# Attention schedule rework: relative-value matmuls, output stages, score-table prefetch and sync queue order, with a shorter layernorm chain and fewer clears

A Trainium2 kernel in raw Bass, reviewed for correctness before it was run.

## The reference

~~~python
import numpy as np
import jax
import jax.numpy as jnp
def _softmax(x, axis=-1):
    return jax.nn.softmax(x, axis=axis)
def _gelu(x):
    return jax.nn.gelu(x, approximate=True)
def _silu(x):
    return jax.nn.silu(x)
def _sigmoid(x):
    return jax.nn.sigmoid(x)
def _layernorm(x, axis=-1, eps=1e-05):
    m = jnp.mean(x, axis=axis, keepdims=True)
    v = jnp.var(x, axis=axis, keepdims=True)
    return (x - m) / jnp.sqrt(v + eps)
def _scatter_add(tgt, idx, src, axis=0):
    return tgt.at[idx].add(src)
def _segment_sum(src, seg, n):
    return jax.ops.segment_sum(src, seg, n)
kernel_name = 'mk_seq_preln_d1_jaxref_r8_ed78f1'
def setup_inputs(seed: int=0):
    np.random.seed(seed)
    _w = jnp.asarray
    def _L0_attn_setup():
        import jax, jax.numpy as jnp
        import numpy as np
        N_HEAD = 16
        key = jax.random.key(seed)
        ks = jax.random.split(key, 5)
        B, T, C = (4, 128, 128)
        d = C // N_HEAD
        x = jax.random.normal(ks[0], (B, T, C), dtype=jnp.float32)
        w_attn = jax.random.normal(ks[1], (C, 3 * C), dtype=jnp.float32) * 0.02
        w_proj = jax.random.normal(ks[2], (C, C), dtype=jnp.float32) * 0.02
        embk = 0.02 * jax.random.normal(ks[3], (T, d), dtype=jnp.float32)
        embv = 0.02 * jax.random.normal(ks[4], (T, d), dtype=jnp.float32)
        return {'x': x, 'w_attn': w_attn, 'w_proj': w_proj, 'embk': embk, 'embv': embv}
    _L0_attn_in = _L0_attn_setup()
    def _L0_ffn_setup():
        import jax, jax.numpy as jnp
        import numpy as np
        DIM = 128
        INTER = 128
        N_EXPERTS = 8
        TOPK = 2
        N_SHARED = 2
        key = jax.random.key(seed)
        ks = jax.random.split(key, 10)
        s = 0.02
        return {'x': jax.random.normal(ks[0], (4, 256, DIM), dtype=jnp.float32), 'gate_w': jax.random.normal(ks[1], (N_EXPERTS, DIM), dtype=jnp.float32) * s, 'gate_bias': jax.random.normal(ks[2], (N_EXPERTS,), dtype=jnp.float32) * s, 'w1': jax.random.normal(ks[3], (N_EXPERTS, INTER, DIM), dtype=jnp.float32) * s, 'w3': jax.random.normal(ks[4], (N_EXPERTS, INTER, DIM), dtype=jnp.float32) * s, 'w2': jax.random.normal(ks[5], (N_EXPERTS, DIM, INTER), dtype=jnp.float32) * s, 'sw1': jax.random.normal(ks[6], (N_SHARED * INTER, DIM), dtype=jnp.float32) * s, 'sw3': jax.random.normal(ks[7], (N_SHARED * INTER, DIM), dtype=jnp.float32) * s, 'sw2': jax.random.normal(ks[8], (DIM, N_SHARED * INTER), dtype=jnp.float32) * s}
    _L0_ffn_in = _L0_ffn_setup()
    _d = {'L0_attn_x': _L0_attn_in['x'], 'L0_attn_w_attn': _L0_attn_in['w_attn'], 'L0_attn_w_proj': _L0_attn_in['w_proj'], 'L0_attn_embk': _L0_attn_in['embk'], 'L0_attn_embv': _L0_attn_in['embv'], 'L0_ffn_gate_w': _L0_ffn_in['gate_w'], 'L0_ffn_gate_bias': _L0_ffn_in['gate_bias'], 'L0_ffn_w1': _L0_ffn_in['w1'], 'L0_ffn_w3': _L0_ffn_in['w3'], 'L0_ffn_w2': _L0_ffn_in['w2'], 'L0_ffn_sw1': _L0_ffn_in['sw1'], 'L0_ffn_sw3': _L0_ffn_in['sw3'], 'L0_ffn_sw2': _L0_ffn_in['sw2']}
    _x0 = _d['L0_attn_x']
    _d['L0_attn_x'] = jax.random.normal(jax.random.fold_in(jax.random.key(seed), 1), (8, 512, 128), dtype=_x0.dtype)
    del _x0
    return _d
def reference(L0_attn_x, L0_attn_w_attn, L0_attn_w_proj, L0_attn_embk, L0_attn_embv, L0_ffn_gate_w, L0_ffn_gate_bias, L0_ffn_w1, L0_ffn_w3, L0_ffn_w2, L0_ffn_sw1, L0_ffn_sw3, L0_ffn_sw2):
    def _L0_attn_ref(x, w_attn, w_proj, embk, embv):
        import jax, jax.numpy as jnp
        import numpy as np
        N_HEAD = 16
        B, T, C = x.shape
        H = N_HEAD
        d = C // H
        qkv = x @ w_attn
        q, k, v = jnp.split(qkv, 3, axis=2)
        q = q.reshape(B, T, H, d).transpose(0, 2, 1, 3)
        k = k.reshape(B, T, H, d).transpose(0, 2, 1, 3)
        v = v.reshape(B, T, H, d).transpose(0, 2, 1, 3)
        idx = jnp.arange(T)
        rel = jnp.tril(idx[:, None] - idx[None, :])
        rk = embk[rel]
        rv = embv[rel]
        scale = 1.0 / np.sqrt(d).astype(np.float32)
        att = jnp.einsum('bhtd,bhsd->bhts', q, k) * scale + jnp.einsum('bhtd,tsd->bhts', q, rk)
        causal = idx[None, :] <= idx[:, None]
        att = jnp.where(causal[None, None], att, -jnp.inf)
        att = jax.nn.softmax(att, axis=-1)
        y = jnp.einsum('bhts,bhsd->bhtd', att, v) + jnp.einsum('bhts,tsd->bhtd', att, rv)
        y = y.transpose(0, 2, 1, 3).reshape(B, T, C)
        return y @ w_proj
    def _L0_ffn_ref(x, gate_w, gate_bias, w1, w3, w2, sw1, sw3, sw2):
        import jax, jax.numpy as jnp
        import numpy as np
        DIM = 128
        INTER = 128
        N_EXPERTS = 8
        TOPK = 2
        N_SHARED = 2
        shape = x.shape
        xt = x.reshape(-1, shape[-1])
        scores = jax.nn.softmax((xt @ gate_w.T).astype(jnp.float32), axis=-1)
        _, idx = jax.lax.top_k(scores + gate_bias, TOPK)
        weights = jnp.take_along_axis(scores, idx, axis=1).astype(x.dtype)
        y = jnp.zeros_like(xt)
        for e in range(N_EXPERTS):
            gate_e = jnp.sum(jnp.where(idx == e, weights, 0.0), axis=1)
            h = jax.nn.silu(xt @ w1[e].T) * (xt @ w3[e].T)
            y = y + gate_e[:, None] * (h @ w2[e].T)
        z = jax.nn.silu(xt @ sw1.T) * (xt @ sw3.T) @ sw2.T
        return (y + z).reshape(shape)
    x = L0_attn_x
    x = x + _L0_attn_ref(_layernorm(x, axis=-1), L0_attn_w_attn, L0_attn_w_proj, L0_attn_embk, L0_attn_embv)
    x = x + _L0_ffn_ref(_layernorm(x, axis=-1), L0_ffn_gate_w, L0_ffn_gate_bias, L0_ffn_w1, L0_ffn_w3, L0_ffn_w2, L0_ffn_sw1, L0_ffn_sw3, L0_ffn_sw2)
    return x
_drawn_inputs = setup_inputs
def setup_inputs(seed=0):
    import zlib
    import numpy as np
    out = dict(_drawn_inputs(seed))
    spreads = {}
    factors = {'L0_attn_w_attn': 8.0,
     'L0_attn_w_proj': 8.0,
     'L0_attn_embk': 8.0,
     'L0_attn_embv': 8.0,
     'L0_ffn_gate_w': 8.0,
     'L0_ffn_gate_bias': 8.0,
     'L0_ffn_w1': 8.0,
     'L0_ffn_w3': 8.0,
     'L0_ffn_w2': 8.0,
     'L0_ffn_sw1': 6.881,
     'L0_ffn_sw3': 6.836,
     'L0_ffn_sw2': 6.84}
    for name, (base, spread) in spreads.items():
        noise = np.random.default_rng([zlib.crc32(name.encode()), seed]).standard_normal(out[name].shape)
        drawn = base * np.exp(spread * noise) if base else spread * noise
        out[name] = jnp.asarray(drawn.astype(out[name].dtype))
    for name, factor in factors.items():
        out[name] = (out[name] * factor).astype(out[name].dtype)
    return out
~~~

## The kernel before

This version passed the check below.

Parts that the change does not touch are left out, as marked.

~~~python
from contextlib import ExitStack
import numpy as np
import concourse.bass as bass
from concourse import mybir
F32 = mybir.dt.float32
BF16 = mybir.dt.bfloat16
ALU = mybir.AluOpType
ACT = mybir.ActivationFunctionType
AX = mybir.AxisListType
P = 128
B, T, C = 8, 512, 128
H, D = 16, 8
NI = T // P
NREL = 128
TILES = B * NI
SCALE = 1.0 / np.sqrt(np.float32(D))
EPS = 1e-5
BIG = 1e30
GB = 2
G = B // GB
NH = GB * H
QUADS = NH // 4
Q_PART = [0, 0, 1, 1, 2, 0]
K_PART = [0, 1, 0, 1, 0, 2]
NPART = len(Q_PART)
KR = D * NPART
VD = D + 1
E = 8
TOPK = 2
NSH = 2
CH = 512
GI = G * NI
NQ = GI * QUADS
NEAR = 5
RSLOTS = 3
WSLOTS = 8
PROBS = 5
MINS = 32
MISC = 3
HEADS_OF = [4, 2, 1, 1]
UNITS = [(q, w) for q in range(NQ) for w in range(4 // HEADS_OF[q // QUADS % NI])]
NU = len(UNITS)
FIRST = [UNITS.index((q, 0)) for q in range(NQ)] + [NU]
def row(q):
    return q // QUADS % NI
def last(q):
    return FIRST[q + 1] - 1
def heads_before(m):
    return sum(HEADS_OF[row(q)] for q, w in UNITS[:m])
HEADS_BEFORE = [heads_before(m) for m in range(NU + 1)]
def rel_slots():
    at = []
    for q in range(NQ):
        ahead = 4 if row(q) == 0 else 6
        at.append(max(0, q - ahead, *at[-1:]))
    return at
REL_STEP = rel_slots()
READ_STEP = [max(REL_STEP[q] + 1, q - 4) for q in range(NQ)]
RV_AT = (7, 8, 9, 10)
YT_AT = (11, 12)
YB_AT = 14
PJ_AT = 16
SLOTS = NU + PJ_AT + 2
def post(m):
    ops = []
    for e in range(GI):
        n = m - last(QUADS * e + QUADS - 1)
        if n in RV_AT:
            ops.append(("rv", e, RV_AT.index(n)))
        if n in YT_AT:
            ops.append(("yt", e, YT_AT.index(n)))
        if n == YB_AT:
            ops.append(("yb", e))
        if n == PJ_AT:
            ops.append(("pj", e))
    return ops
def av_quad(m):
    if 0 <= m - 5 < NU and last(UNITS[m - 5][0]) == m - 5:
        return UNITS[m - 5][0]
    return None
def misc_plan():
    uses = []
    for m in range(SLOTS):
        for q in range(NQ):
            if m == FIRST[REL_STEP[q]]:
                uses.append((("rel", q), m, m + 1))
        q = av_quad(m)
        if q is not None and q % 4 == 0:
            uses.append((("av", q // 4), m, last(q + 3) + 6))
        for kind, *what in post(m):
            if kind != "rv":
                uses.append(((kind, *what), m, m + 2))
            elif what[1] == 0:
                uses.append((("rv", what[0]), m, m + len(RV_AT) + 1))
    bank, before, free, holder = {}, {}, [0] * MISC, [None] * MISC
    for use, start, end in uses:
        n = min(range(MISC), key=lambda k: (free[k], k))
        assert free[n] <= start + 1
        bank[use] = n
        if holder[n] is not None:
            before[use] = holder[n]
        holder[n], free[n] = use, end
    return bank, before
def on_act(m):
    q, w = UNITS[m]
    return row(q) > 0 and w % 2 == 1
COPIES = {flag: [0] + [sum(on_act(n) == flag for n in range(m + 1)) for m in range(NU)] for flag in (True, False)}
# ... lines 108 to 110 left out
def qkv_part(nc, t, x, w_attn, w_proj, e_k, e_k127, e_k127h, e_v, e_v127, part_of_row, qk_rows, v_dram, w_slots):
    with ExitStack() as ctx:
        sb = lambda name, shape, dt: ctx.enter_context(nc.sbuf_tensor(name, shape, dt))
        sem = lambda name: ctx.enter_context(nc.semaphore(name))
        ps = lambda name, shape: ctx.enter_context(nc.psum_tensor(name, shape, F32))
        GT = GB * NI
# ... lines 117 to 120 left out
        rstd = sb("rstd", [P, TILES], F32)
        xnT = sb("xnT", [P, 2, GT * P], F32)
        parts = sb("parts", [P, 2, 2, 3, GT * P], BF16)
        k32 = sb("k32", [P, 2, GT * P], F32)
        rest = sb("rest", [P, 2, 2, GT * P], F32)
        vg = sb("vg", [P, 2, GT, H, VD], F32)
        ek = sb("ek", [KR, NREL], F32)
        ekr = sb("ekr", [KR, 2, NREL], F32)
        ekp = sb("ekp", [KR, 3, NREL], BF16)
        k127 = sb("k127", [KR, 1], F32)
        k127h = sb("k127h", [P, 1], F32)
        nk127h = sb("nk127h", [P, 1], F32)
        v127 = sb("v127", [P, C], F32)
        rowsel = sb("rowsel", [KR, 3], F32)
        xT_ps = ps("xT_ps", [P, 2, 512])
        q_ps = ps("q_ps", [P, 2, 512])
        k_ps = ps("k_ps", [P, 2, 512])
        v_ps = ps("v_ps", [P, 2, 512])
        w_in = sem("w_in")
        vec_in = sem("vec_in")
        tab_in = sem("tab_in")
        wp_in = sem("wp_in")
        bias_done = sem("bias_done")
        id_done = sem("id_done")
        x_in = [sem(f"x_in{g}") for g in range(G)]
        sum_done = sem("sum_done")
        mean_done = sem("mean_done")
        xc_done = sem("xc_done")
        sq_done = sem("sq_done")
        ssq_done = sem("ssq_done")
        var_done = sem("var_done")
        sd_done = sem("sd_done")
        rstd_done = sem("rstd_done")
        xn_done = sem("xn_done")
        xT_ready = sem("xT_ready")
        xnT_done = sem("xnT_done")
        q_ready = sem("q_ready")
# ... lines 158 to 171 left out
        NOUT = 2 * NPART + 1
        block = ctx.enter_context(nc.Block())
        @block.sync
        def _(sp):
            def load_x(g):
                lot = slice(g * GT, (g + 1) * GT)
                sp.dma_start(xs[:, lot, :], x_tiles[:, lot, :]).then_inc(x_in[g], 16)
            load_x(0)
            sp.dma_start(w_sb[:, :], w_attn).then_inc(w_in, 16)
# ... lines 181 to 189 left out
            for g in range(G):
# ... lines 191 to 199 left out
                if g == 0:
                    sp.wait_ge(mask_done, 4)
                    for n in range(WSLOTS):
                        sp.dma_start(w_slots[n].rearrange("p a c h -> p a (c h)"),
# ... lines 204 to 208 left out
            sp.wait_ge(mask_out, 16 * WSLOTS)
        @block.gpsimd
        def _(pool):
            nc.gpsimd.memset(t["ident"][:, :], 0.0).then_inc(id_done, 1)
            wait(pool, id_done, 1)
            nc.gpsimd.affine_select(out=t["ident"][:, :], in_=t["ident"][:, :], compare_op=ALU.not_equal, fill=1.0,
                                    base=0, pattern=[[-1, P]], channel_multiplier=1).then_inc(id_done, 1)
            nc.gpsimd.memset(vg[:, :, :, :, D:VD], 1.0).then_inc(ones_done, 1)
            nc.gpsimd.memset(t["near"][:, :, :, :, :], 0.0).then_inc(mask_done, 1)
            pool.wait_ge(mask_done, 1)
            for a in range(2):
                nc.gpsimd.affine_select(out=t["near"][:, 0, a, 2 * P:4 * P, :], in_=t["near"][:, 0, a, 2 * P:4 * P, :],
                                        compare_op=ALU.is_ge, fill=BIG, base=P, pattern=[[-1, 2 * P], [0, 2]],
                                        channel_multiplier=1).then_inc(mask_done, 1)
            nc.gpsimd.memset(t["qkb"][:, :, :, :], 0.0).then_inc(mask_done, 1)
            for g in range(G):
                for n in range(2):
                    wait(pool, p2_done, 2 * g + 1 + n)
                    nc.gpsimd.tensor_tensor(parts[:, g % 2, n, 2, :], rest[:, g % 2, n, :], parts[:, g % 2, n, 1, :],
                                            ALU.subtract).then_inc(p3_done, 1)
        @block.tensor
        def _(pe):
            wait(pe, id_done, 2)
            pe.wait_ge(w_in, 16)
            for g in range(G):
# ... lines 234 to 248 left out
                wait(pe, vg_done, g)
                for n in range(GT):
                    ins = nc.tensor.matmul(v_ps[:, n // 4, (n % 4) * P:(n % 4 + 1) * P], xnT[:, g % 2, n * P:(n + 1) * P],
                                           w_sb[:, 2 * C:3 * C], start=True, stop=True)
                ins.then_inc(v_ready, 1)
        @block.scalar
        def _(act):
            def stats(g):
                lot = slice(g * GT, (g + 1) * GT)
                act.wait_ge(xc_done, g + 1)
                wait(act, ssq_done, g)
                nc.scalar.activation(sq[:, :, :], xs[:, lot, :], ACT.Square).then_inc(sq_done, 1)
                act.wait_ge(var_done, g + 1)
                nc.scalar.activation(stat[:, 4, lot], stat[:, 3, lot], ACT.Sqrt).then_inc(sd_done, 1)
            def copy_turned(g):
                h = g % 2
                wait(act, v_ready, g - 1)
                for n in range(2):
                    act.wait_ge(xT_ready, 2 * g + 1 + n)
                    nc.scalar.activation(xnT[:, h, n * 512:(n + 1) * 512], xT_ps[:, n, :], ACT.Copy).then_inc(xnT_done, 1)
            def split(g):
# ... lines 270 to 273 left out
                act.wait_ge(k_ready, 2 * g + 2)
                act.wait_ge(bias_done, 1)
                nc.scalar.activation(k32[:, h, :], k_ps[:, :, :], ACT.Identity, bias=nk127h[:, 0:1],
                                     scale=-float(SCALE)).then_inc(k32_done, 1)
                act.wait_ge(k32_done, g + 1)
                nc.scalar.activation(parts[:, h, 1, 0, :], k32[:, h, :], ACT.Copy).then_inc(p1_done, 1)
# ... lines 280 to 291 left out
        def _(dve):
            def stats(g):
                lot = slice(g * GT, (g + 1) * GT)
                dve.wait_ge(x_in[g], 16)
                nc.vector.tensor_reduce(stat[:, 0, lot], xs[:, lot, :], AX.X, ALU.add).then_inc(sum_done, 1)
                dve.wait_ge(sum_done, g + 1)
                nc.vector.tensor_scalar(stat[:, 1, lot], stat[:, 0, lot], 1.0 / C, None, ALU.mult).then_inc(mean_done, 1)
                dve.wait_ge(mean_done, g + 1)
                nc.vector.tensor_tensor(xs[:, lot, :], xs[:, lot, :],
                                        stat[:, 1, lot].unsqueeze(2).to_broadcast([P, GT, C]),
                                        ALU.subtract).then_inc(xc_done, 1)
                dve.wait_ge(sq_done, g + 1)
                nc.vector.tensor_reduce(stat[:, 2, lot], sq[:, :, :], AX.X, ALU.add).then_inc(ssq_done, 1)
                dve.wait_ge(ssq_done, g + 1)
                nc.vector.tensor_scalar(stat[:, 3, lot], stat[:, 2, lot], 1.0 / C, EPS, ALU.mult,
                                        ALU.add).then_inc(var_done, 1)
                dve.wait_ge(sd_done, g + 1)
                nc.vector.reciprocal(rstd[:, lot], stat[:, 4, lot]).then_inc(rstd_done, 1)
                dve.wait_ge(rstd_done, g + 1)
                dve.wait_ge(xc_done, g + 1)
                nc.vector.tensor_tensor(xs[:, lot, :], xs[:, lot, :],
                                        rstd[:, lot].unsqueeze(2).to_broadcast([P, GT, C]),
                                        ALU.mult).then_inc(xn_done, 1)
            def split(g):
                h = g % 2
                wait(dve, p3_done, 2 * (g - 1))
                dve.wait_ge(p1_done, 2 * g + 1)
                nc.vector.tensor_tensor(rest[:, h, 0, :], q_ps[:, :, :].rearrange("p a n -> p (a n)"),
                                        parts[:, h, 0, 0, :], ALU.subtract).then_inc(rest_done, 1)
                dve.wait_ge(p1_done, 2 * g + 2)
                nc.vector.tensor_tensor(rest[:, h, 1, :], k32[:, h, :], parts[:, h, 1, 0, :],
                                        ALU.subtract).then_inc(rest_done, 1)
                dve.wait_ge(v_ready, g + 1)
                wait(dve, out_done[h], 16 * NOUT * (g // 2))
# ... lines 326 to 333 left out
            def tables():
                dve.wait_ge(tab_in, 16 * 4)
                nc.vector.memset(t["te"][:, :], 0.0).then_inc(tab, 1)
                dve.wait_ge(vec_in, 16 * 2)
                nc.vector.tensor_scalar(ekr[:, 0, :], ek[:, :], -1.0, k127[:, 0:1], ALU.mult, ALU.add).then_inc(tab, 1)
                dve.wait_ge(tab, 2)
                nc.vector.tensor_tensor(t["tv"][:, :, :], t["tv"][:, :, :],
                                        v127[:, 0:D].unsqueeze(1).to_broadcast([P, NREL, D]), ALU.subtract).then_inc(tab, 1)
                nc.vector.tensor_copy(ekp[:, 0, :], ekr[:, 0, :]).then_inc(tab, 1)
                dve.wait_ge(tab, 4)
                nc.vector.tensor_tensor(ekr[:, 1, :], ekr[:, 0, :], ekp[:, 0, :], ALU.subtract).then_inc(tab, 1)
                dve.wait_ge(tab, 5)
                nc.vector.tensor_copy(ekp[:, 1, :], ekr[:, 1, :]).then_inc(tab, 1)
                dve.wait_ge(tab, 6)
                nc.vector.tensor_tensor(ekp[:, 2, :], ekr[:, 1, :], ekp[:, 1, :], ALU.subtract).then_inc(tab, 1)
                dve.wait_ge(tab, 7)
                nc.vector.tensor_scalar(ekr[:, 0, :], ekp[:, 0, :], rowsel[:, 0:1], None, ALU.mult).then_inc(tab, 1)
                dve.wait_ge(tab, 8)
                nc.vector.scalar_tensor_tensor(out=ekr[:, 1, :], in0=ekp[:, 1, :], scalar=rowsel[:, 1:2],
                                               in1=ekr[:, 0, :], op0=ALU.mult, op1=ALU.add).then_inc(tab, 1)
                dve.wait_ge(tab, 9)
                nc.vector.scalar_tensor_tensor(out=t["te"][0:KR, :], in0=ekp[:, 2, :], scalar=rowsel[:, 2:3],
                                               in1=ekr[:, 1, :], op0=ALU.mult, op1=ALU.add).then_inc(tab, 1)
            dve.wait_ge(vec_in, 16 * 2)
            nc.vector.tensor_scalar(nk127h[:, :], k127h[:, :], -1.0, None, ALU.mult).then_inc(bias_done, 1)
            stats(0)
            for g in range(G):
                if g + 1 < G:
                    stats(g + 1)
                else:
                    tables()
                split(g)
def attention_part(nc, t, x, qk_rows, v_dram, w_slots, x1_dram):
    bank_of, before = misc_plan()
    with ExitStack() as ctx:
        sb = lambda name, shape, dt: ctx.enter_context(nc.sbuf_tensor(name, shape, dt))
        ps = lambda name, shape: ctx.enter_context(nc.psum_tensor(name, shape, F32))
        sem = lambda name: ctx.enter_context(nc.semaphore(name))
# ... lines 372 to 384 left out
        yn = sb("yn", [P, GB, C], F32)
        ynT = sb("ynT", [P, GB, P], F32)
        x1 = sb("x1", [P, 2, GB, C], F32)
        qk_ps = ps("qk_ps", [P, 3, 512])
        tp_ps = ps("tp_ps", [P, 2, 512])
        misc_ps = ps("misc_ps", [P, MISC, 512])
        clear_done = sem("clear_done")
        qkb_in = [sem(f"qkb_in{n}") for n in range(QUADS)]
        v_in = [sem(f"v_in{n}") for n in range(2)]
        xr_in = [sem(f"xr_in{n}") for n in range(2)]
        x1_out = [sem(f"x1_out{n}") for n in range(2)]
        w_out = [sem(f"w_out{n}") for n in range(WSLOTS)]
        near_in = [sem(f"near_in{n}") for n in range(NEAR)]
# ... lines 398 to 424 left out
        READ = {
# ... lines 426 to 432 left out
        def take(pe, *use):
            if use in before:
                kind, *what = before[use]
                pe.wait_ge(*READ[kind](*what))
            return misc_ps[:, bank_of[use], :]
        def misc(*use):
            return misc_ps[:, bank_of[use], :]
        with nc.Block() as block:
            @block.sync
            def _(sp):
                def load_qk(g, u):
                    if g:
                        sp.wait_ge(qk_ready, last(GI // G * QUADS * (g - 1) + QUADS * (NI - 1) + u) + 1)
                    b, h = divmod(4 * u, H)
                    src = qk_rows[:, :, h:h + 4, g * GB + b, :, :].rearrange("r d h k t -> (r d) h (k t)")
                    dst = qkb[0:KR, 4 * u:4 * u + 4, :, :].rearrange("p h k t -> p h (k t)")
                    sp.dma_start(dst, src).then_inc(qkb_in[u], 16)
                def load_v(g):
                    if g >= 2:
                        sp.wait_ge(av_done, NI * QUADS * (g - 1))
                    sp.dma_start(vb[:, g % 2, :, :], v_dram[:, g * GB * NI:(g + 1) * GB * NI, :]).then_inc(v_in[g % 2], 16)
                def put_rel(q):
                    k = q % WSLOTS
# ... lines 456 to 460 left out
                    dst = bass.AP(whole.tensor, whole.offset + 2, [[pitch + 2, P], [2 * P * 2, 2], [1, 2 * P]])
                    sp.dma_start(dst, relS[:, q % RSLOTS, :, :, :].rearrange("p a j h -> p a (j h)")).then_inc(w_out[k], 16)
                def get_near(q):
                    k = q % WSLOTS
                    c = P if row(q) == 0 else 0
# ... lines 466 to 471 left out
                def load_residual(e):
                    g, i = divmod(e, NI)
                    wait(sp, x1_done, e - 1)
                    sp.dma_start(xr[:, e % 2, :, :], x_tiles[:, g * GB:(g + 1) * GB, i, :]).then_inc(xr_in[e % 2], 16)
                def store(e):
                    g, i = divmod(e, NI)
                    sp.wait_ge(x1_done, e + 1)
                    sp.dma_start(x1_tiles[:, g * GB:(g + 1) * GB, i, :], x1[:, e % 2, :, :]).then_inc(x1_out[e % 2], 16)
                for u in range(QUADS):
                    load_qk(0, u)
                load_v(0)
                for k in range(NQ + QUADS):
                    g, u = divmod(k - 1 - QUADS * (NI - 1), NI * QUADS)
                    if k > QUADS * (NI - 1) and u < QUADS and g + 1 < G:
                        load_qk(g + 1, u)
                    if k % (NI * QUADS) == 6 and k // (NI * QUADS) + 1 < G:
                        load_v(k // (NI * QUADS) + 1)
                    for q in range(NQ):
                        if READ_STEP[q] == k:
                            get_near(q)
                    for q in range(NQ):
                        if REL_STEP[q] == k:
                            put_rel(q)
                    if k % QUADS == 1 and k < NQ:
                        load_residual(k // QUADS)
                    if k % QUADS == 0 and k >= 2 * QUADS:
                        store(k // QUADS - 2)
                store(GI - 1)
                for n in range(2):
                    sp.wait_ge(x1_out[n], 16 * GI // 2)
            @block.gpsimd
            def _(pool):
                def near_probs(q):
                    e, u = divmod(q, QUADS)
                    i = row(q)
                    wait_copied(pool, last(q))
                    if u == 0 and e >= 2:
                        pool.wait_ge(rv_ready, len(RV_AT) * (e - 1))
                    dst = pcT[:, e % 2, :, 4 * u:4 * u + 4].rearrange("p t h -> p h t")
                    if i == 0:
                        nc.gpsimd.tensor_copy(dst, pT[:, q % 2, :, 0:P]).then_inc(pc_done, 1)
                        return
                    near_q = q - QUADS * (e // NI + 1)
                    wait(pool, pc_done, q)
                    nc.gpsimd.affine_select(out=ptmp[:, :, :], in_=pT[:, q % 2, :, (i - 1) * P:i * P],
                                            compare_op=ALU.is_gt, fill=0.0, base=0, pattern=[[0, 4], [-1, P]],
                                            channel_multiplier=1).then_inc(ptmp_done, 1)
                    pool.wait_ge(ptmp_done, near_q + 1)
                    nc.gpsimd.tensor_tensor(dst, ptmp[:, :, :], pT[:, q % 2, :, i * P:(i + 1) * P],
                                            ALU.add).then_inc(pc_done, 1)
                for q in range(NQ):
                    near_probs(q)
            @block.tensor
            def _(pe):
                def rel(q):
                    e, u = divmod(q, QUADS)
                    i = row(q)
                    if i == 0:
                        pe.wait_ge(qkb_in[u], 16 * (e // NI + 1))
                    bank = take(pe, "rel", q)
                    for h in range(4):
# ... lines 533 to 556 left out
                def av(q):
# ... lines 558 to 564 left out
                    bank = misc("av", q // 4)
                    wait_copied(pe, last(q))
                    for j in range(i + 1):
                        for h in range(4):
                            n = 4 * a + h
                            ins = nc.tensor.matmul(bank[32 * h:32 * h + VD, a * P:(a + 1) * P],
                                                   vb[:, g % 2, b * NI + j, n * VD:(n + 1) * VD],
                                                   pT[:, q % 2, h, j * P:(j + 1) * P],
                                                   start=(a == 0 and j == 0), stop=(a == 3 and j == i),
                                                   skip_group_check=True)
                    ins.then_inc(av_done, 1)
                def rv(e, c):
                    if c == 0:
                        pe.wait_ge(pc_done, QUADS * (e + 1))
                        take(pe, "rv", e)
                    bank = misc("rv", e)
                    lot = 32 // len(RV_AT)
                    for a in range(lot * c, lot * (c + 1)):
                        for tq in range(4):
                            tau = 32 * tq + a
                            ins = nc.tensor.matmul(bank[32 * tq:32 * tq + NH, a * D:(a + 1) * D], pcT[:, e % 2, tau, :],
                                                   tv[:, tau, :], start=True, stop=True)
                    ins.then_inc(rv_ready, 1)
                def yt(e, b):
                    pe.wait_ge(av_copied, GB * e + b + 1)
# ... lines 590 to 600 left out
                def pj(e):
                    pe.wait_ge(ynT_done, e + 1)
                    bank = take(pe, "pj", e)
                    for b in range(GB):
                        ins = nc.tensor.matmul(bank[:, b * C:(b + 1) * C], ynT[:, b, :], wp[:, :], start=True, stop=True)
                    ins.then_inc(pj_ready, 1)
                do = {"rv": rv, "yt": yt, "yb": yb, "pj": pj}
                pe.wait_ge(clear_done, 1)
                for q in range(NQ):
                    if REL_STEP[q] == 0:
                        rel(q)
                for m in range(SLOTS):
                    if m < NU:
                        qk(m)
                    if 0 <= m - 3 < NU:
                        tp(m - 3)
                    for q in range(NQ):
                        if m and m == FIRST[REL_STEP[q]]:
                            rel(q)
                    if av_quad(m) is not None:
# ... lines 621 to 683 left out
            def _(dve):
# ... lines 685 to 694 left out
                def scores_min(m):
# ... lines 696 to 701 left out
                    for h in range(HEADS_OF[i]):
                        k = HEADS_BEFORE[m] + h
                        a, r = divmod(HEADS_OF[i] * w + h, 2)
                        scores = qk_ps[:, m % 3, h * wide:(h + 1) * wide]
                        nc.vector.tensor_tensor_reduce(out=scores, in0=scores, in1=near[:, q % NEAR, a, 4 * P - wide:4 * P, r],
                                                       scale=1.0, scalar=3e38, op0=ALU.add, op1=ALU.min,
                                                       accum_out=nmin[:, k % MINS:k % MINS + 1]).then_inc(min_done, 1)
                def near_values(e):
                    dve.wait_ge(rv_ready, len(RV_AT) * (e + 1))
                    wait(dve, ysum_done, GB * e)
                    nc.vector.transpose(rvn[:, :, :].rearrange("p n d -> p d n"),
                                        misc("rv", e)[:, 0:32 * D].rearrange("p (t d) -> p d t", d=D)).then_inc(rvn_done, 1)
                def normalise(e, b):
                    n = GB * e + b
                    dve.wait_ge(yt_ready, n + 1)
# ... lines 717 to 719 left out
                    nc.vector.tensor_tensor(ysum[:, b, :, :].rearrange("p (u q) d -> p u q d", u=4),
                                            turned[:, :, :, 0:D],
                                            rvn[:, H * b:H * (b + 1), :].rearrange("p (u q) d -> p u q d", u=4),
                                            ALU.add).then_inc(ysum_done, 1)
                    dve.wait_ge(ysum_done, n + 1)
                    dve.wait_ge(rden_done, n + 1)
                    wait(dve, yb_ready, e)
                    nc.vector.tensor_tensor(yn[:, b, :].rearrange("p (h d) -> p h d", d=D), ysum[:, b, :, :],
                                            rden[:, b, :, :].rearrange("p u q -> p (u q)").unsqueeze(2).to_broadcast([P, H, D]),
                                            ALU.mult).then_inc(yn_done, 1)
                def residual(e):
                    dve.wait_ge(xr_in[e % 2], 16 * (e // 2 + 1))
                    dve.wait_ge(pj_ready, e + 1)
                    wait(dve, x1_out[e % 2], 16 * (e // 2))
                    nc.vector.tensor_tensor(x1[:, e % 2, :, :],
                                            misc("pj", e)[:, 0:GB * C].rearrange("p (b c) -> p b c", b=GB),
                                            xr[:, e % 2, :, :], ALU.add).then_inc(x1_done, 1)
                nc.vector.memset(qk_ps[:, :, :], 0.0)
                nc.vector.memset(tp_ps[:, :, :], 0.0)
                nc.vector.memset(misc_ps[:, :, :], 0.0).then_inc(clear_done, 1)
                for m in range(SLOTS):
                    if 0 <= m - 4 < NU and not on_act(m - 4):
                        pT_copy(m - 4)
                    if m < NU:
                        scores_min(m)
                    for kind, *what in post(m - 1) if m else []:
                        if kind == "rv" and what[1] == len(RV_AT) - 1:
                            near_values(what[0])
                        if kind == "yt":
                            normalise(*what)
                        if kind == "pj":
                            residual(*what)
def expert_part(nc, t, x1_dram, gate_w, gate_bias, w1, w3, w2, out):
    NM = NSH + E
    with ExitStack() as ctx:
        sb = lambda name, shape, dt: ctx.enter_context(nc.sbuf_tensor(name, shape, dt))
        signals = []
        def sem(name):
            signals.append(ctx.enter_context(nc.semaphore(name)))
            return signals[-1]
        ps = lambda name, shape: ctx.enter_context(nc.psum_tensor(name, shape, F32))
        CT = CH // P
        NG = 4
        LT = TILES // NG
        TURNS = 2
        CHUNKS = TILES // CT // TURNS
        NY = E + 1
        AC = 1 + CT * E
# ... lines 768 to 796 left out
        w_in = ctx.enter_context(nc.semaphore("w2_in"))
        x1_in = [ctx.enter_context(nc.semaphore(f"x1_in{n}")) for n in range(NG)]
        order_done = ctx.enter_context(nc.semaphore("order_done"))
        sum_done = ctx.enter_context(nc.semaphore("sum2_done"))
        mean_done = ctx.enter_context(nc.semaphore("mean2_done"))
        xc_done = ctx.enter_context(nc.semaphore("xc2_done"))
        ssq_done = ctx.enter_context(nc.semaphore("ssq2_done"))
        var_done = ctx.enter_context(nc.semaphore("var2_done"))
        sd_done = ctx.enter_context(nc.semaphore("sd2_done"))
        rstd_done = ctx.enter_context(nc.semaphore("rstd2_done"))
# ... lines 807 to 856 left out
        NCHAIN = 2 + 3 + 5 * TOPK + TOPK - 1 + 1
# ... lines 858 to 866 left out
        def gates_shift(dve, j):
# ... lines 868 to 870 left out
            then(nc.vector.tensor_reduce(red[:, 0, :], lgp, AX.X, ALU.max))
            nc.vector.tensor_tensor(lg[:, :, :], lgp, wide(0), ALU.subtract).then_inc(sh_done, 1)
        def gates_softmax(dve, j):
            then = chained(dve, j, 1)
# ... lines 875 to 889 left out
        def gates_write(dve, j, buf):
# ... lines 891 to 893 left out
            nc.vector.tensor_tensor(gates[:, buf, :, :], score[:, :, :], tmp[:, :, :],
                                    ALU.mult).then_inc(gates_done, 1)
        x1_tiles = x1_dram.rearrange("b (i p) c -> p (b i) c", p=P)
        out_tiles = out.rearrange("b (i p) c -> p (b i) c", p=P)
        with nc.Block() as block:
            @block.sync
            def _(sp):
                for n in range(NG):
                    lot = slice(n * LT, (n + 1) * LT)
                    sp.dma_start(x1s[:, lot, :], x1_tiles[:, lot, :]).then_inc(x1_in[n], 16)
                for dst, src in ((gw[:, :], gate_w), (gb[:, :], gate_bias), (w1_sb[:, :, :], w1), (w3_sb[:, :, :], w3),
                                 (w2_sb[:, :, :], w2)):
                    sp.dma_start(dst, src).then_inc(w_in, 16)
            @block.gpsimd
            def _(pool):
                for e in range(E):
                    ins = nc.gpsimd.memset(order[:, e:e + 1], float(E - e))
# ... lines 911 to 917 left out
            def _(act):
                for n in range(TILES):
                    act.wait_ge(xc_done, n // LT + 1)
                    wait(act, ssq_done, n - 3)
                    nc.scalar.activation(sq[:, n % 4, :], xc[:, n, :], ACT.Square,
                                         accum_out=stat[:, 2, n:n + 1]).then_inc(ssq_done, 1)
                act.wait_ge(var_done, 1)
                nc.scalar.activation(stat[:, 4, :], stat[:, 3, :], ACT.Sqrt).then_inc(sd_done, 1)
                normalise(act, 0, 0, held(0))
                copy_turned(act, 0, held(0))
                exponentials(act, 0)
            @block.vector
            def _(dve):
                for n in range(NG):
                    lot = slice(n * LT, (n + 1) * LT)
                    dve.wait_ge(x1_in[n], 16)
                    nc.vector.tensor_reduce(stat[:, 0, lot], x1s[:, lot, :], AX.X, ALU.add).then_inc(sum_done, 1)
                    dve.wait_ge(sum_done, n + 1)
                    nc.vector.tensor_scalar(stat[:, 1, lot], stat[:, 0, lot], 1.0 / C, None, ALU.mult).then_inc(mean_done, 1)
                    dve.wait_ge(mean_done, n + 1)
                    nc.vector.tensor_tensor(xc[:, lot, :], x1s[:, lot, :],
                                            stat[:, 1, lot].unsqueeze(2).to_broadcast([P, LT, C]),
                                            ALU.subtract).then_inc(xc_done, 1)
                dve.wait_ge(ssq_done, TILES)
                nc.vector.tensor_scalar(stat[:, 3, :], stat[:, 2, :], 1.0 / C, EPS, ALU.mult, ALU.add).then_inc(var_done, 1)
                dve.wait_ge(sd_done, 1)
                nc.vector.reciprocal(rstd[:, :], stat[:, 4, :]).then_inc(rstd_done, 1)
                dve.wait_ge(rstd_done, 1)
                scales(dve, 0, 0, held(0))
# ... lines 947 to 955 left out
        with nc.Fori(0, TURNS) as g:
            def following(c):
                return (g * CHUNKS + c + 1) * CT if c + 1 < CHUNKS else ((g + 1) % TURNS) * CHUNKS * CT
            with nc.Block() as block:
# ... lines 960 to 1020 left out
                def _(dve):
                    def hidden(c, m):
# ... lines 1023 to 1028 left out
                        nc.vector.tensor_tensor(hT[:, k % 4, :], silu[:, k % 2, :], h3_ps[:, k % 2, :],
                                                ALU.mult).then_inc(hT_done, 1)
                    def add(c, u):
                        k = NY * c + u
                        dve.wait_ge(y_ready, k + 1)
                        if u == 0:
                            wait(dve, out_done[c % 2], 16 * (c // 2))
                            ys = y_ps[:, k % 2, :].rearrange("p (n c) -> p n c", c=C)
                            nc.vector.tensor_tensor(acc[:, c % 2, :, :], ys,
                                                    x1s[:, bass.ds((g * CHUNKS + c) * CT, CT), :],
                                                    ALU.add).then_inc(acc_done, 1)
                            return
                        wait(dve, gates_done, c)
                        for n in range(CT):
                            dve.wait_ge(acc_done, AC * c + 1 + (CT * (u - 2) + n + 1 if u > 1 else 0))
                            nc.vector.scalar_tensor_tensor(out=acc[:, c % 2, n, :],
                                                           in0=y_ps[:, k % 2, n * P:(n + 1) * P],
                                                           scalar=gates[:, held(c), n, u - 1:u], in1=acc[:, c % 2, n, :],
                                                           op0=ALU.mult, op1=ALU.add).then_inc(acc_done, 1)
                    for c in range(CHUNKS):
                        for m in range(NM):
# ... lines 1050 to 1066 left out
def block_kernel(nc, x, w_attn, w_proj, e_k, e_k127, e_k127h, e_v, e_v127, part_of_row, gate_w, gate_bias, w1, w3, w2,
                 out):
    qk_rows = nc.dram_tensor("qk_rows", [NPART, D, H, B, 2, T], BF16, kind="Internal").ap()
    w_slots = nc.dram_tensor("w_slots", [WSLOTS, P, 2, 2 * P, 2], F32, kind="Internal").ap()
    v_dram = nc.dram_tensor("v_dram", [P, TILES, H * VD], F32, kind="Internal").ap()
    x1_dram = nc.dram_tensor("x1_dram", [B, T, C], F32, kind="Internal").ap()
    with ExitStack() as ctx:
        sb = lambda name, shape, dt: ctx.enter_context(nc.sbuf_tensor(name, shape, dt))
# ... lines 1075 to 1083 left out
def kernel(**inputs):
# ... lines 1085 to 1092 left out
    arrays = {
# ... lines 1094 to 1096 left out
        "e_k": np.tile(ek[::-1].T, (len(K_PART), 1)),
        "e_k127": np.tile(ek[-1], len(K_PART))[:, None],
        "e_k127h": np.repeat(ek[-1], H)[:, None],
        "e_v": ev[turn],
        "e_v127": np.broadcast_to(np.tile(ev[-1], H), (P, C)),
# ... lines 1102 to 1110 left out
    for name, v in arrays.items():
        v = np.ascontiguousarray(v)
        feed[f"in_{name}"] = v
        args.append(nc.dram_tensor(f"in_{name}", v.shape, mybir.dt.from_np(v.dtype), kind="ExternalInput").ap())
    args.append(nc.dram_tensor("out_0", x.shape, F32, kind="ExternalOutput").ap())
# ... lines 1116 to 1119 left out
~~~

## The change

The relative-value matmuls of one query row block are spread over the score units of the next block, so they fill tensor-engine gaps instead of running as one burst. More relative-score slots and an interleaved startup order bring the first tables in sooner. The layernorm folds its mean and variance steps into neighbouring instructions. Memsets and PSUM clears whose bytes are written anyway are dropped or shortened.

~~~diff
--- before.py
+++ after.py
@@ -31,9 +31,9 @@
 CH = 512
 GI = G * NI
 NQ = GI * QUADS
 NEAR = 5
-RSLOTS = 3
+RSLOTS = 5
 WSLOTS = 8
 PROBS = 5
 MINS = 32
 MISC = 3
@@ -55,29 +55,38 @@
         at.append(max(0, q - ahead, *at[-1:]))
     return at
 REL_STEP = rel_slots()
 READ_STEP = [max(REL_STEP[q] + 1, q - 4) for q in range(NQ)]
-RV_AT = (7, 8, 9, 10)
-YT_AT = (11, 12)
-YB_AT = 14
-PJ_AT = 16
-SLOTS = NU + PJ_AT + 2
+for first_rels in range(REL_STEP.count(0) - 1):
+    READ_STEP[first_rels] = 0
+RV_QUADS = (1, 3, 5, 7)
+YT_AT = (2, 3)
+YB_AT = 5
+PJ_AT = 7
+AV_LAG = 5
+RV_TAIL = (7, 8, 9, 10)
+def rv_slot(e, c):
+    if e + 1 < GI:
+        return last(QUADS * (e + 1) + RV_QUADS[c]) + AV_LAG
+    return NU - 1 + RV_TAIL[c]
+SLOTS = rv_slot(GI - 1, len(RV_QUADS) - 1) + PJ_AT + 2
 def post(m):
     ops = []
     for e in range(GI):
-        n = m - last(QUADS * e + QUADS - 1)
-        if n in RV_AT:
-            ops.append(("rv", e, RV_AT.index(n)))
+        for c in range(len(RV_QUADS)):
+            if m == rv_slot(e, c):
+                ops.append(("rv", e, c))
+        n = m - rv_slot(e, len(RV_QUADS) - 1)
         if n in YT_AT:
             ops.append(("yt", e, YT_AT.index(n)))
         if n == YB_AT:
             ops.append(("yb", e))
         if n == PJ_AT:
             ops.append(("pj", e))
     return ops
 def av_quad(m):
-    if 0 <= m - 5 < NU and last(UNITS[m - 5][0]) == m - 5:
-        return UNITS[m - 5][0]
+    if 0 <= m - AV_LAG < NU and last(UNITS[m - AV_LAG][0]) == m - AV_LAG:
+        return UNITS[m - AV_LAG][0]
     return None
 def misc_plan():
     uses = []
     for m in range(SLOTS):
@@ -90,9 +99,9 @@
         for kind, *what in post(m):
             if kind != "rv":
                 uses.append(((kind, *what), m, m + 2))
             elif what[1] == 0:
-                uses.append((("rv", what[0]), m, m + len(RV_AT) + 1))
+                uses.append((("rv", what[0]), m, rv_slot(what[0], len(RV_QUADS) - 1) + 2))
     bank, before, free, holder = {}, {}, [0] * MISC, [None] * MISC
     for use, start, end in uses:
         n = min(range(MISC), key=lambda k: (free[k], k))
         assert free[n] <= start + 1
@@ -129,8 +138,9 @@
         ekp = sb("ekp", [KR, 3, NREL], BF16)
         k127 = sb("k127", [KR, 1], F32)
         k127h = sb("k127h", [P, 1], F32)
         nk127h = sb("nk127h", [P, 1], F32)
+        eps = sb("eps", [P, 1], F32)
         v127 = sb("v127", [P, C], F32)
         rowsel = sb("rowsel", [KR, 3], F32)
         xT_ps = ps("xT_ps", [P, 2, 512])
         q_ps = ps("q_ps", [P, 2, 512])
@@ -143,13 +153,11 @@
         bias_done = sem("bias_done")
         id_done = sem("id_done")
         x_in = [sem(f"x_in{g}") for g in range(G)]
         sum_done = sem("sum_done")
-        mean_done = sem("mean_done")
         xc_done = sem("xc_done")
         sq_done = sem("sq_done")
         ssq_done = sem("ssq_done")
-        var_done = sem("var_done")
         sd_done = sem("sd_done")
         rstd_done = sem("rstd_done")
         xn_done = sem("xn_done")
         xT_ready = sem("xT_ready")
@@ -213,15 +221,16 @@
             wait(pool, id_done, 1)
             nc.gpsimd.affine_select(out=t["ident"][:, :], in_=t["ident"][:, :], compare_op=ALU.not_equal, fill=1.0,
                                     base=0, pattern=[[-1, P]], channel_multiplier=1).then_inc(id_done, 1)
             nc.gpsimd.memset(vg[:, :, :, :, D:VD], 1.0).then_inc(ones_done, 1)
-            nc.gpsimd.memset(t["near"][:, :, :, :, :], 0.0).then_inc(mask_done, 1)
+            nc.gpsimd.memset(t["near"][:, 0, :, 2 * P:4 * P, :], 0.0).then_inc(mask_done, 1)
             pool.wait_ge(mask_done, 1)
             for a in range(2):
                 nc.gpsimd.affine_select(out=t["near"][:, 0, a, 2 * P:4 * P, :], in_=t["near"][:, 0, a, 2 * P:4 * P, :],
                                         compare_op=ALU.is_ge, fill=BIG, base=P, pattern=[[-1, 2 * P], [0, 2]],
                                         channel_multiplier=1).then_inc(mask_done, 1)
-            nc.gpsimd.memset(t["qkb"][:, :, :, :], 0.0).then_inc(mask_done, 1)
+            nc.gpsimd.memset(t["qkb"][:, :, :, :].bitcast(F32), 0.0)
+            nc.gpsimd.memset(t["near"][:, :, :, 0:2 * P, :], 0.0).then_inc(mask_done, 1)
             for g in range(G):
                 for n in range(2):
                     wait(pool, p2_done, 2 * g + 1 + n)
                     nc.gpsimd.tensor_tensor(parts[:, g % 2, n, 2, :], rest[:, g % 2, n, :], parts[:, g % 2, n, 1, :],
@@ -257,10 +266,12 @@
                 lot = slice(g * GT, (g + 1) * GT)
                 act.wait_ge(xc_done, g + 1)
                 wait(act, ssq_done, g)
                 nc.scalar.activation(sq[:, :, :], xs[:, lot, :], ACT.Square).then_inc(sq_done, 1)
-                act.wait_ge(var_done, g + 1)
-                nc.scalar.activation(stat[:, 4, lot], stat[:, 3, lot], ACT.Sqrt).then_inc(sd_done, 1)
+                act.wait_ge(ssq_done, g + 1)
+                act.wait_ge(bias_done, 1)
+                nc.scalar.activation(stat[:, 4, lot], stat[:, 2, lot], ACT.Sqrt, bias=eps[:, 0:1],
+                                     scale=1.0 / C).then_inc(sd_done, 1)
             def copy_turned(g):
                 h = g % 2
                 wait(act, v_ready, g - 1)
                 for n in range(2):
@@ -294,18 +305,13 @@
                 lot = slice(g * GT, (g + 1) * GT)
                 dve.wait_ge(x_in[g], 16)
                 nc.vector.tensor_reduce(stat[:, 0, lot], xs[:, lot, :], AX.X, ALU.add).then_inc(sum_done, 1)
                 dve.wait_ge(sum_done, g + 1)
-                nc.vector.tensor_scalar(stat[:, 1, lot], stat[:, 0, lot], 1.0 / C, None, ALU.mult).then_inc(mean_done, 1)
-                dve.wait_ge(mean_done, g + 1)
-                nc.vector.tensor_tensor(xs[:, lot, :], xs[:, lot, :],
-                                        stat[:, 1, lot].unsqueeze(2).to_broadcast([P, GT, C]),
-                                        ALU.subtract).then_inc(xc_done, 1)
+                nc.vector.scalar_tensor_tensor(out=xs[:, lot, :], in0=stat[:, 0, lot].unsqueeze(2).to_broadcast([P, GT, C]),
+                                               scalar=-1.0 / C, in1=xs[:, lot, :], op0=ALU.mult,
+                                               op1=ALU.add).then_inc(xc_done, 1)
                 dve.wait_ge(sq_done, g + 1)
                 nc.vector.tensor_reduce(stat[:, 2, lot], sq[:, :, :], AX.X, ALU.add).then_inc(ssq_done, 1)
-                dve.wait_ge(ssq_done, g + 1)
-                nc.vector.tensor_scalar(stat[:, 3, lot], stat[:, 2, lot], 1.0 / C, EPS, ALU.mult,
-                                        ALU.add).then_inc(var_done, 1)
                 dve.wait_ge(sd_done, g + 1)
                 nc.vector.reciprocal(rstd[:, lot], stat[:, 4, lot]).then_inc(rstd_done, 1)
                 dve.wait_ge(rstd_done, g + 1)
                 dve.wait_ge(xc_done, g + 1)
@@ -353,8 +359,9 @@
                                                in1=ekr[:, 0, :], op0=ALU.mult, op1=ALU.add).then_inc(tab, 1)
                 dve.wait_ge(tab, 9)
                 nc.vector.scalar_tensor_tensor(out=t["te"][0:KR, :], in0=ekp[:, 2, :], scalar=rowsel[:, 2:3],
                                                in1=ekr[:, 1, :], op0=ALU.mult, op1=ALU.add).then_inc(tab, 1)
+            nc.vector.memset(eps[:, :], EPS)
             dve.wait_ge(vec_in, 16 * 2)
             nc.vector.tensor_scalar(nk127h[:, :], k127h[:, :], -1.0, None, ALU.mult).then_inc(bias_done, 1)
             stats(0)
             for g in range(G):
@@ -387,9 +394,8 @@
         x1 = sb("x1", [P, 2, GB, C], F32)
         qk_ps = ps("qk_ps", [P, 3, 512])
         tp_ps = ps("tp_ps", [P, 2, 512])
         misc_ps = ps("misc_ps", [P, MISC, 512])
-        clear_done = sem("clear_done")
         qkb_in = [sem(f"qkb_in{n}") for n in range(QUADS)]
         v_in = [sem(f"v_in{n}") for n in range(2)]
         xr_in = [sem(f"xr_in{n}") for n in range(2)]
         x1_out = [sem(f"x1_out{n}") for n in range(2)]
@@ -476,27 +482,34 @@
                 def store(e):
                     g, i = divmod(e, NI)
                     sp.wait_ge(x1_done, e + 1)
                     sp.dma_start(x1_tiles[:, g * GB:(g + 1) * GB, i, :], x1[:, e % 2, :, :]).then_inc(x1_out[e % 2], 16)
-                for u in range(QUADS):
+                for u in range(3):
                     load_qk(0, u)
-                load_v(0)
                 for k in range(NQ + QUADS):
-                    g, u = divmod(k - 1 - QUADS * (NI - 1), NI * QUADS)
-                    if k > QUADS * (NI - 1) and u < QUADS and g + 1 < G:
-                        load_qk(g + 1, u)
-                    if k % (NI * QUADS) == 6 and k // (NI * QUADS) + 1 < G:
-                        load_v(k // (NI * QUADS) + 1)
                     for q in range(NQ):
-                        if READ_STEP[q] == k:
+                        if READ_STEP[q] == k > 0:
                             get_near(q)
                     for q in range(NQ):
                         if REL_STEP[q] == k:
                             put_rel(q)
+                        if REL_STEP[q] == k == 0:
+                            if q + 3 < QUADS:
+                                load_qk(0, q + 3)
+                            if q:
+                                get_near(q - 1)
+                    g, u = divmod(k - 1 - QUADS * (NI - 1), NI * QUADS)
+                    if k > QUADS * (NI - 1) and u < QUADS and g + 1 < G:
+                        load_qk(g + 1, u)
+                    if k == 0:
+                        load_v(0)
+                    if k % (NI * QUADS) == 6 and k // (NI * QUADS) + 1 < G:
+                        load_v(k // (NI * QUADS) + 1)
                     if k % QUADS == 1 and k < NQ:
                         load_residual(k // QUADS)
-                    if k % QUADS == 0 and k >= 2 * QUADS:
-                        store(k // QUADS - 2)
+                    if k % QUADS == 4 and k >= 3 * QUADS:
+                        store(k // QUADS - 3)
+                store(GI - 2)
                 store(GI - 1)
                 for n in range(2):
                     sp.wait_ge(x1_out[n], 16 * GI // 2)
             @block.gpsimd
@@ -505,9 +518,9 @@
                     e, u = divmod(q, QUADS)
                     i = row(q)
                     wait_copied(pool, last(q))
                     if u == 0 and e >= 2:
-                        pool.wait_ge(rv_ready, len(RV_AT) * (e - 1))
+                        pool.wait_ge(rv_ready, len(RV_QUADS) * (e - 1))
                     dst = pcT[:, e % 2, :, 4 * u:4 * u + 4].rearrange("p t h -> p h t")
                     if i == 0:
                         nc.gpsimd.tensor_copy(dst, pT[:, q % 2, :, 0:P]).then_inc(pc_done, 1)
                         return
@@ -577,9 +590,9 @@
                     if c == 0:
                         pe.wait_ge(pc_done, QUADS * (e + 1))
                         take(pe, "rv", e)
                     bank = misc("rv", e)
-                    lot = 32 // len(RV_AT)
+                    lot = 32 // len(RV_QUADS)
                     for a in range(lot * c, lot * (c + 1)):
                         for tq in range(4):
                             tau = 32 * tq + a
                             ins = nc.tensor.matmul(bank[32 * tq:32 * tq + NH, a * D:(a + 1) * D], pcT[:, e % 2, tau, :],
@@ -604,9 +617,8 @@
                     for b in range(GB):
                         ins = nc.tensor.matmul(bank[:, b * C:(b + 1) * C], ynT[:, b, :], wp[:, :], start=True, stop=True)
                     ins.then_inc(pj_ready, 1)
                 do = {"rv": rv, "yt": yt, "yb": yb, "pj": pj}
-                pe.wait_ge(clear_done, 1)
                 for q in range(NQ):
                     if REL_STEP[q] == 0:
                         rel(q)
                 for m in range(SLOTS):
@@ -706,9 +718,9 @@
                         nc.vector.tensor_tensor_reduce(out=scores, in0=scores, in1=near[:, q % NEAR, a, 4 * P - wide:4 * P, r],
                                                        scale=1.0, scalar=3e38, op0=ALU.add, op1=ALU.min,
                                                        accum_out=nmin[:, k % MINS:k % MINS + 1]).then_inc(min_done, 1)
                 def near_values(e):
-                    dve.wait_ge(rv_ready, len(RV_AT) * (e + 1))
+                    dve.wait_ge(rv_ready, len(RV_QUADS) * (e + 1))
                     wait(dve, ysum_done, GB * e)
                     nc.vector.transpose(rvn[:, :, :].rearrange("p n d -> p d n"),
                                         misc("rv", e)[:, 0:32 * D].rearrange("p (t d) -> p d t", d=D)).then_inc(rvn_done, 1)
                 def normalise(e, b):
@@ -733,18 +745,15 @@
                     wait(dve, x1_out[e % 2], 16 * (e // 2))
                     nc.vector.tensor_tensor(x1[:, e % 2, :, :],
                                             misc("pj", e)[:, 0:GB * C].rearrange("p (b c) -> p b c", b=GB),
                                             xr[:, e % 2, :, :], ALU.add).then_inc(x1_done, 1)
-                nc.vector.memset(qk_ps[:, :, :], 0.0)
-                nc.vector.memset(tp_ps[:, :, :], 0.0)
-                nc.vector.memset(misc_ps[:, :, :], 0.0).then_inc(clear_done, 1)
                 for m in range(SLOTS):
                     if 0 <= m - 4 < NU and not on_act(m - 4):
                         pT_copy(m - 4)
                     if m < NU:
                         scores_min(m)
                     for kind, *what in post(m - 1) if m else []:
-                        if kind == "rv" and what[1] == len(RV_AT) - 1:
+                        if kind == "rv" and what[1] == len(RV_QUADS) - 1:
                             near_values(what[0])
                         if kind == "yt":
                             normalise(*what)
                         if kind == "pj":
~~~

## The check

The check is the build for the chip, then a run in the instruction-level simulator with its race detector on. The run must end, and the outputs must be finite and agree with the reference within bounds. The ways it can end:

A. it passes
B. a data race: two accesses to the same memory (SBUF, PSUM or DRAM) that nothing orders, a PSUM bank conflict among them
C. a semaphore race: a wait that different increments can meet, or an increment or clear that is not ordered with a wait and can change what the wait sees
D. deadlock or hang: instructions wait on each other for ever, whether the build finds the cycle, the simulator stops, or the run times out
E. NaN or inf turns up in an output or on the way
F. wrong values: finite, but they differ from the reference by more than the check allows
G. a read of memory that was never written or still holds another tile's data, or an access out of bounds
H. the build refuses the kernel: no space, an operand or instruction that the hardware rules do not allow, or a check of the builder such as low-precision accumulation
I. the chip stops the program with an error

## The review, before the run

**Removed PSUM clear.**
- The first three `rel` calls take misc banks 0, 1 and 2, each with four heads by 128 columns.
- Units 0 to 7 are row 0, four heads by 128 columns, so every `qk_ps` and `tp_ps` bank is first filled completely.
- `av` writes only `32 * h:32 * h + VD`, but the other rows already held stale `rel` data before this change. Safe.

**Smaller `near` memset.**
- Row 0 reads columns `3P:4P`, which `get_near` appears to load (its body is partly hidden).
- Later rows load `2P:4P`, and `0:2P` is still zeroed.
- `mask_done` still reaches 4.
- The `qkb` memset has no increment, but a later Pool memset and the block boundary follow it. The `bitcast(F32)` covers an even count.

**Layernorm.**
- `sum * (-1/C) + x` and `sqrt(ssq/C + eps)` are algebraically the same as before.
- `eps` is written ahead of the instruction that raises `bias_done`, on the same engine, and ACT waits for `bias_done`.
- `ssq_done` now orders the square root. Safe.

**Startup order.**
- `load_qk(0, 3..7)` each follow a `put_rel` that depends only on earlier loads.
- `READ_STEP[0..3] = 0` matches the explicit `get_near(q - 1)`. No cycle here.

**`misc_plan`.** Walked through a full 88-unit group. The tight places, units 94 to 108 among them, meet `free[n] <= start + 1` with equality, and the pattern then repeats. The tail also fits. The assertion holds.

**Sync queue against the delayed output stages (least trust).** `load_residual(e)` is unchanged: it runs at `k = 8e + 1` and does `wait(sp, x1_done, e - 1)`, so it needs `residual(e - 2)`.

The output stages moved later:
- `rv_slot(e, 3) = last(8(e+1) + 7) + 5`, and `pj` follows 7 units after.
- DVE runs `residual` one unit later still, after `scores_min(m)` of that unit.
- `residual(e - 2)` therefore sits at unit `FIRST[8e] + 12`.

Take e = 4, k = 33:
- Sync waits for `x1_done >= 3`, which is `residual(2)`.
- `pj(2)` is at `last(31) + 12 = FIRST[32] + 11`, so DVE reaches `residual(2)` at `FIRST[32] + 12`.
- Quads 32 to 39 are row 0 with one unit each, and quads 40 and 41 have two each. That unit is `FIRST[42]`.
- DVE must first finish `scores_min` for quads 37 to 41 and the first unit of 42, each of which needs its `get_near`.
- `REL_STEP[37] = 33`, so `READ_STEP[37] = 34`. `READ_STEP[42] = 38`.
- Sync issues those reads only after leaving step 33. By then it has issued `get_near` up to quad 36.

So sync waits for `residual(2)`, DVE waits for the near table of quad 37, and that table waits for sync. `x1_done` stays at 2. PE stalls as well.

e = 2 and e = 3 pass. The required units are `FIRST[19]` and `FIRST[27]`, whose reads are at steps 15 and 23, before k = 17 and k = 25. e = 5 has the same fault: it needs quad 46, read at step 42, while sync is held at step 41.

The old schedule had room: `residual(2)` fell at `FIRST[24] + 16`, in row 3. The `store` calls were moved to fit the new timing: `store(k // QUADS - 3)` at `k % 8 == 4` waits for `FIRST[8(j-1)] + 12`, which is reachable. `load_residual` was not moved, and `xr` still has two slots.

**A second doubt, not settled by the shown code.** The SBUF copy of `av` is now held until `yt` about eight quads later. If its hidden buffer has only two slots with a reuse wait, ACT would block even earlier, with the same kind of failure.

**Races.** The other reused buffers keep their waits: `pcT` on `rv_ready`, `rvn` on `ysum_done`, `x1` on `x1_out`. `relS` has more slots. No unordered pair was found before the stall.

Chances: A 4%, B 2%, C 1%, D 89%, E 1%, F 1%, G 1%, H 1%, I 0%.

Forecast: D.

## The result

The version deadlocked.

~~~text
DeadlockException: Deadlock detected!
simulate(): machine quiescent with 26 timeline(s) still parked — deadlock:
  core 0 I-10507: parked on SemWait { wait: SyncWait { sync_type: semaphore, id: 164, ant_name: Some("min_done"), wait_mode: sem_ge_imm, wait_value: Some(152), wait_reg: None }, receive_overhead_ns: 8 }
  core 0 I-10508: parked on DeviceAcquire { device: Engine { engine: Activation, component: WAIT_STAGE }, role: OTHER, parts: DeviceParts { mask: 65535, mode: 0 } }
  core 0 I-10509: parked on DeviceAcquire { device: Engine { engine: Activation, component: WAIT_STAGE }, role: OTHER, parts: DeviceParts { mask: 65535, mode: 0 } }
  core 0 I-10510: parked on DeviceAcquire { device: Engine { engine: Activation, component: WAIT_STAGE }, role: OTHER, parts: DeviceParts { mask: 65535, mode: 0 } }
  core 0 I-10512: parked on DeviceAcquire { device: Engine { engine: Activation, component: WAIT_STAGE }, role: OTHER, parts: DeviceParts { mask: 65535, mode: 0 } }
  core 0 I-12755: parked on SemWait { wait: SyncWait { sync_type: semaphore, id: 158, ant_name: Some("near_in2"), wait_mode: sem_ge_imm, wait_value: Some(128), wait_reg: None }, receive_overhead_ns: 7 }
  core 0 I-12756: parked on DeviceAcquire { device: Engine { engine: DVE, component: WAIT_STAGE }, role: OTHER, parts: DeviceParts { mask: 65535, mode: 0 } }
  core 0 I-12757: parked on DeviceAcquire { device: Engine { engine: DVE, component: WAIT_STAGE }, role: OTHER, parts: DeviceParts { mask: 65535, mode: 0 } }
  core 0 I-12758: parked on DeviceAcquire { device: Engine { engine: DVE, component: WAIT_STAGE }, role: OTHER, parts: DeviceParts { mask: 65535, mode: 0 } }
  core 0 I-12760: parked on DeviceAcquire { device: Engine { engine: DVE, component: WAIT_STAGE }, role: OTHER, parts: DeviceParts { mask: 65535, mode: 0 } }
  core 0 I-1539: parked on SemWait { wait: SyncWait { sync_type: semaphore, id: 168, ant_name: Some("pTv_done"), wait_mode: sem_ge_imm, wait_value: Some(51), wait_reg: None }, receive_overhead_ns: 35 }
  core 0 I-1541: parked on DeviceAcquire { device: Engine { engine: Pool, component: WAIT_STAGE }, role: OTHER, parts: DeviceParts { mask: 65535, mode: 0 } }
  core 0 I-16352: parked on DeviceAcquire { device: Engine { engine: DVE, component: WAIT_STAGE }, role: OTHER, parts: DeviceParts { mask: 65535, mode: 0 } }
  core 0 I-16353: parked on DeviceAcquire { device: Engine { engine: DVE, component: WAIT_STAGE }, role: OTHER, parts: DeviceParts { mask: 65535, mode: 0 } }
[cut]
~~~

## Why

**Fault.** The output stages moved later, but the line that loads the residual kept its place in the sync queue: `if k % QUADS == 1 and k < NQ:` with `load_residual(k // QUADS)`. That function runs `wait(sp, x1_done, e - 1)`, because `xr` has two slots. So `load_residual(e)` needs `residual(e - 2)`.

**Unit numbers.** One group has 8 + 16 + 32 + 32 = 88 units, so `FIRST[32]` = 88. `rv_slot(2, 3)` is `last(31)` + 5 = 92, and `pj(2)` is at 92 + 7 = 99. DVE takes `post(m - 1)` after `scores_min(m)`, so `residual(2)` follows `scores_min(100)`. Quads 32 to 39 are units 88 to 95, quad 40 is 96 and 97, and quad 41 is 98 and 99. Unit 100 is therefore the first of quad 42.

**Code order.**
- Sync: at k = 33 it issues `get_near(36)`, then `load_residual(4)`, which waits for `x1_done` to reach 3. `get_near(37)` is at step 34, since `REL_STEP[37]` is 33. Quad 42 is read at step 38.
- DVE: `scores_min` of quad 37 is at unit 93, and `residual(2)` comes after unit 100.

DVE waits at unit 93 for the near table of quad 37. Sync holds that table behind `load_residual(4)`, which waits for a `residual(2)` that DVE reaches only after unit 100. The cycle is closed.

**The tool's message.** DVE is parked on `near_in2` with value 128. Index 2 and 128 / 16 = 8 fills mean 2 + 5 × 7 = quad 37. ACT waits for `min_done` 152, which is 38 quads of four heads, through quad 37. Pool waits for `pTv_done` 51. Group 0 gives 48 DVE copies, and quads 32 to 34 give three more. DVE would make the 51st at slot 94, just past the stall.

**Why it worked before.** `PJ_AT` 16 counted from `last(23)` = 55, so `residual(2)` followed unit 72, in quad 28. Its table was read at step 24, before step 33.

**Repair, not run.** No repair is shown. A small one is to change the condition to `if k % QUADS == 6 and k < NQ:`. `residual(e - 2)` follows unit `FIRST[8e]` + 12. Its furthest quad is 8e + 10, when block e is row 0, and that quad is read at step 8e + 6. `get_near` comes earlier in the same step, so the table is issued before the wait. `residual(e)` itself comes after quad 8e + 16 has started, or after every quad for the last two blocks, so the load is not late. This also clears e = 5, which needs quad 46 (read at step 42) while it waits at step 41. It removes the cycle and leaves every check in place.

The layernorm change, the dropped clears and the startup order have no part in this cycle.

**Not settled.** The cut output shows no park of the sync queue or of PE, so the sync wait comes from the code. The form of the `near_in` wait is left out of the listing and is inferred from the numbers. Whether the repaired version passes, or another fault waits further on, is unknown.

## On a chip

The chip would hang as well. The cycle rests on the program order of two queues and their semaphore waits in the code, not on timing, and the Trainium skill's page "Debugging Trainium Hangs" lists an unsatisfiable set of semaphore waits among the causes of kernel hangs.

## The review in hindsight

The review was right in letter and place. The deciding step was to leave the engines' own order and set the sync queue's step numbers against DVE's unit numbers: "So sync waits for `residual(2)`, DVE waits for the near table of quad 37, and that table waits for sync." The tool's `near_in2` at 128 is that same quad. Trying e = 2 and e = 3 as well kept the claim from being a guess, since both pass.

One doubt was not borne out. The second doubt said that, if the SBUF copy of `av` has only two slots with a reuse wait, ACT would "block even earlier". The run shows ACT parked on `min_done` 152, which belongs to quad 37, so it did not stop earlier on that buffer. Whether that buffer would cause trouble later is still open. The sentence that PE stalls too is plausible, but the part of the output printed does not show it.

## What to carry to other kernels

When a stage is moved later, list every wait on its semaphore in the other queues, in-order DMA queues included, and recompute each one. For each such wait, find what the producing engine must finish before it signals, and check that the waiting queue has already issued everything which that work needs from it. Test the trips where the step-to-unit ratio changes: here e = 2 and e = 3 pass, and the cycle closes at e = 4, where a row with one unit per quad follows one with four.
